# A change to a kernel

A Trainium2 kernel in raw Bass. Each change is traced through the code before it is run; then its result is given, and at the end why.

## The inputs

From the reference program:

~~~python
kernel_name = 'mk_cond_resid_d4_seqx_r4_663d24'
~~~

The reference program's inputs, by name, type and shape:

~~~text
x: float32 [32, 64, 512]
itok_B_0_7: int32 [32]
fside_8xS_0: float32 [8, 64]
itok_B_0_6: int32 [32]
itok_B_1_198: int32 [32]
L0_cond_weights: float32 [8, 64, 64]
L1_cond_Wg: float32 [512, 2048]
L1_cond_Wu: float32 [512, 2048]
L1_cond_Wd: float32 [2048, 512]
L1_cond_Ag: float32 [8, 512, 16]
L1_cond_Bg: float32 [8, 16, 2048]
L1_cond_Au: float32 [8, 512, 16]
L1_cond_Bu: float32 [8, 16, 2048]
L1_cond_Ad: float32 [8, 2048, 16]
L1_cond_Bd: float32 [8, 16, 512]
L2_cond_W: float32 [512, 512]
L2_cond_A: float32 [8, 16, 512]
L2_cond_Bm: float32 [8, 512, 16]
L2_cond_scalings: float32 [8]
L3_cond_weights: float32 [200, 64, 64]
~~~

## The kernel

This version passes the check below. Parts that the changes do not touch are left out, as marked.

~~~python
import concourse.bass as bass
from concourse import mybir
from contextlib import ExitStack
def conditioned_residual_stack(nc, x, idx_a, bias0, idx_b, idx_c, w0, wg, wu, wd, ag, bg, au, bu, ad, bd,
                               w2, a2, b2, scal2, w3, out):
    f32, r32, i32 = mybir.dt.float32, mybir.dt.float32r, mybir.dt.int32
    u32 = mybir.dt.uint32
    ALU = mybir.AluOpType
    ACT = mybir.ActivationFunctionType
    X = mybir.AxisListType.X
    SAMPLES, POS, FEAT = x.shape
    HIDDEN = wg.shape[1]
    ADAPTERS, _, RANK = ag.shape
    P = 128
    PAIRS = SAMPLES // 2
    GP = 4
    GROUPS = PAIRS // GP
    TOK = GP * P
    KT = FEAT // P
    FT = HIDDEN // P
    SLOTS = ADAPTERS * RANK
    T = GROUPS * FT
# ... lines 23 to 27 left out
    ds, ts = bass.ds, bass.ts
    ctx = ExitStack()
    with ctx:
        def sb(name, shape, dt=f32, stack=ctx):
            return stack.enter_context(nc.sbuf_tensor(name, shape, dt))
        def sem(name):
            return ctx.enter_context(nc.semaphore(name))
        bank = [ctx.enter_context(nc.psum_tensor(f"bank{i}", [P, 512], f32)) for i in range(8)]
        X1 = sb("X1", [P, PAIRS, FEAT])
        ident = sb("ident", [P, P])
# ... lines 38 to 47 stand in the diff
        DN = FEAT + SLOTS
        DMAS = 6
        stage = [sb(f"stage{s}", [P, GU + DN], f32, early) for s in range(2)]
        gu = [sb(f"gu{s}", [P, 2, 2, KT + 1, P], r32, early) for s in range(2)]
        s_wload = [sem(f"s_wload{s}") for s in range(2)]
        s_guh, s_gul, s_up = sem("s_guh"), sem("s_gul"), sem("s_up")
        def later(n, least):
            return not isinstance(n, int) or n >= least
        def load_weights(eng, f, s):
            g2 = stage[s][:, 0:GU].rearrange("p (j k f) -> p j k f", j=2, k=KT + 1)
            cols = ds(f * P, P)
            for j, (w, b) in enumerate(((wg, bg_rows), (wu, bu_rows))):
                eng.dma_start(g2[:, j, 0:KT, :], w.rearrange("(k p) f -> p k f", p=P)[:, :, cols]).then_inc(s_wload[s], 16)
                eng.dma_start(g2[:, j, KT, :], b[:, cols]).then_inc(s_wload[s], 16)
            eng.dma_start(stage[s][:, GU:GU + FEAT], wd[cols, :]).then_inc(s_wload[s], 16)
        def load_ad(eng, f, s):
            eng.dma_start(stage[s][:, GU + FEAT:GU + DN], ad_raw[:, ds(f, 1), :]).then_inc(s_wload[s], 16)
        def gu_high(act, t, s, n):
            act.wait_ge(s_wload[s], 16 * DMAS * (n + 1))
            if later(t, 2):
                act.wait_ge(s_up, t - 1)
            nc.scalar.activation(gu[s][:, 0, :, :, :].rearrange("p j k f -> p (j k f)"),
                                 stage[s][:, 0:GU], ACT.Copy).then_inc(s_guh, 1)
        def gu_low(dve, t, s):
            dve.wait_ge(s_guh, t + 1)
# ... lines 73 to 100 stand in the diff
        s_zero, s_tabh, s_tabl = sem("s_zero"), sem("s_tabh"), sem("s_tabl")
        s_xload = [sem(f"s_xload{p}") for p in range(GP)]
        s_xrest = sem("s_xrest")
        s_xkept = [sem(f"s_xkept{s}") for s in range(2)]
        s_w0 = [sem(f"s_w0_{s}") for s in range(2)]
        s_w3 = sem("s_w3")
# ... lines 107 to 113 stand in the diff
                for n, v in enumerate((idx_a, idx_b, idx_c)):
# ... lines 115 to 131 stand in the diff
            def _(pool):
                nc.gpsimd.iota(row_i[:, 0:1], [[0, 1]], base=0, channel_multiplier=1).then_inc(s_consts, 1)
                nc.gpsimd.iota(lane[:, :], [[0, PAIRS]], base=0, channel_multiplier=1).then_inc(s_consts, 1)
                nc.gpsimd.iota(napt[:, :], [[1, ADAPTERS]], base=0, channel_multiplier=0).then_inc(s_consts, 1)
                nc.gpsimd.memset(ident[:, :], 0.0).then_inc(s_pch, 1)
                pool.wait_ge(s_pch, 1)
# ... lines 138 to 155 left out
            def _(act):
                act.dma_start(scal[:, :], scal2.partition_broadcast(P)).then_inc(s_small, 16)
                with nc.allow_non_contiguous_dma(reason="512 values, once"):
                    for s in range(2):
                        act.dma_start(biasT[s * POS:(s + 1) * POS, :], bias0.rearrange("n d -> d n")).then_inc(s_small, 16)
                for j, a in enumerate((ag, au)):
# ... lines 162 to 167 stand in the diff
                    if later(p, 2):
                        act.wait_ge(s_l0, p - 1)
                    nc.scalar.activation(xh[s][:, 0, :], X1[:, ds(p, 1), :].rearrange("p a t -> p (a t)"), ACT.Copy).then_inc(s_xh, 1)
                    act.wait_ge(s_w0[s], 16 * (n + 1))
                    for h in range(2):
# ... lines 173 to 216 stand in the diff
                def link(ins):
                    chain[0] += 1
                    ins.then_inc(s_dch, 1)
                    dve.wait_ge(s_dch, chain[0])
                for s in range(2):
                    nc.vector.memset(w0bd[s][:, :, :].bitcast(f32), 0.0).then_inc(s_zero, 1)
# ... lines 223 to 236 left out
                def bias_and_masks():
# ... lines 238 to 253 left out
                def x_low(p, s):
                    dve.wait_ge(s_xh, p + 1)
                    nc.vector.tensor_tensor(xh[s][:, 1, :], X1[:, ds(p, 1), :].rearrange("p a t -> p (a t)"), xh[s][:, 0, :].bitcast(f32), ALU.subtract)
                    dve.wait_ge(s_w0h, p + 1)
                    for h in range(2):
                        rows = slice(h * POS, (h + 1) * POS)
# ... lines 260 to 466 stand in the diff
                                            ALU.subtract).then_inc(s_wdl, 1)
                def gated(t, s):
                    dve.wait_ge(s_up, t + 1)
                    dve.wait_ge(s_silu, t + 1)
                    nc.vector.tensor_tensor(hid[s][:, :], psUp[:, :], hid[s][:, :], ALU.mult).then_inc(s_hid, 1)
                def hid_low(t, s):
                    dve.wait_ge(s_hh, t + 1)
                    nc.vector.tensor_tensor(hs[s][:, 1, :], hid[s][:, :], hs[s][:, 0, :].bitcast(f32),
                                            ALU.subtract).then_inc(s_hl, 1)
# ... lines 476 to 484 left out
                def x2(g):
                    dve.wait_ge(s_lb, g + 1)
                    for j in range(GP):
                        dst = X1[:, ds(GP * g + j, 1), :].rearrange("p a f -> p (a f)")
                        last = nc.vector.tensor_tensor(dst, psD[j][:, :], dst, ALU.add)
                    last.then_inc(s_x2, 1)
                def step(t, s):
                    gu_low(dve, t, s)
# ... lines 493 to 512 stand in the diff
                def table_low(n):
                    dve.wait_ge(s_th, n + 1)
                    nc.vector.tensor_tensor(tab[n][0][:, 1, :], tab_bank[n][:, :], tab[n][0][:, 0, :].bitcast(f32),
                                            ALU.subtract).then_inc(s_tl, 1)
                for n in range(3):
                    table_low(n)
                ud_mask(GROUPS - 1)
                for n in range(3, TABS):
                    table_low(n)
# ... lines 522 to 543 stand in the diff
                    for j in range(GP):
                        for n, (a, b) in enumerate(((0, 0), (0, 1), (1, 0))):
                            nc.tensor.matmul(psD[j][:, :], hs[s][:, a, j * P:(j + 1) * P], wds[s][:, b, 0:FEAT],
                                             start=(first and n == 0), stop=False)
                    for n, (a, b) in enumerate(((0, 0), (0, 1), (1, 0))):
                        last = nc.tensor.matmul(psUd[:, :], wds[s][:, a, FEAT:DN], hs[s][:, b, :],
                                                start=(first and n == 0), stop=(final and n == 2))
                    last.then_inc(s_down, 1)
                def lora_down(g):
                    pe.wait_ge(s_udl, g + 1)
                    for j in range(GP):
                        for n, (a, b) in enumerate(((0, 0), (0, 1), (1, 0))):
# ... lines 556 to 585 stand in the diff
                        last = nc.tensor.transpose(tab_bank[n][:, k * P:(k + 1) * P], tab[n][1][k], ident[:, :])
                    last.then_inc(s_tt, 1)
                table(0)
                pe.wait_ge(s_silu, T)
                table(1)
                pe.wait_ge(s_tl, 1)
                table(2)
                down(T - 1, 1, final=True)
                pe.wait_ge(s_tl, 3)
# ... lines 595 to 601 stand in the diff
        x2s = [sb(f"x2s{s}", [P, 2, FEAT]) for s in range(2)]
        x2t = [sb(f"x2t{s}", [P, 2, KT, DUO], r32) for s in range(2)]
        u2 = sb("u2", [P, DUO])
        u2s = sb("u2s", [P, 2, DUO], r32)
        x3 = [[sb(f"x3_{s}_{q}", [P, FEAT]) for q in range(2)] for s in range(2)]
# ... lines 607 to 616 left out
        with nc.Block() as block:
            @block.sync
            def _(sp):
                def load(d, s):
                    sp.dma_start(x2s[s][:, :, :], X1[:, ds(2 * d, 2), :]).then_inc(c_x2[s], 16)
# ... lines 622 to 641 left out
            def _(act):
                def xt_high(d, s):
                    for q in range(2):
                        act.wait_ge(c_tr, 2 * d + q + 1)
                        if later(d, 2) and q == 0:
                            act.wait_ge(c_l2, 2 * d - 2)
                        nc.scalar.activation(x2t[s][:, 0, :, q * P:(q + 1) * P],
                                             pT[q][:, :].rearrange("p (k t) -> p k t", k=KT), ACT.Copy).then_inc(c_xh, 1)
                def u_high(d):
                    act.wait_ge(c_um, d + 1)
                    if later(d, 1):
                        act.wait_ge(c_l2, 2 * d)
                    nc.scalar.activation(u2s[:, 0, :], u2[:, :], ACT.Copy).then_inc(c_uh, 1)
                def x3_high(d, s):
                    for q in range(2):
# ... lines 657 to 660 left out
                        for h in range(2):
                            rows = slice(h * POS, (h + 1) * POS)
                            last = nc.scalar.activation(w3bd[q][rows, 0, rows], w3raw[rows, ds(2 * d + q, 1), :], ACT.Copy)
# ... lines 664 to 681 left out
            def _(dve):
                for q in range(2):
                    nc.vector.memset(w3bd[q][:, :, :].bitcast(f32), 0.0).then_inc(c_zero, 1)
                def xt_low(d, s):
                    for q in range(2):
                        dve.wait_ge(c_xh, 2 * d + q + 1)
                        nc.vector.tensor_tensor(x2t[s][:, 1, :, q * P:(q + 1) * P],
                                                pT[q][:, :].rearrange("p (k t) -> p k t", k=KT),
                                                x2t[s][:, 0, :, q * P:(q + 1) * P].bitcast(f32), ALU.subtract).then_inc(c_xl, 1)
                def u_mask(d):
# ... lines 692 to 747 left out
                def transposes(d, s, n):
                    pe.wait_ge(c_x2[s], 16 * (n + 1))
                    for q in range(2):
                        if later(d, 1):
                            pe.wait_ge(c_xl, 2 * d + q - 1)
                        for k in range(KT):
                            last = nc.tensor.transpose(pT[q][:, k * P:(k + 1) * P], x2s[s][:, q, k * P:(k + 1) * P], ident[:, :])
                        last.then_inc(c_tr, 1)
# ... lines 756 to 816 left out
def kernel(**inputs):
# ... lines 818 to 823 left out
    for name in _INS:
        a = _np.ascontiguousarray(inputs[name])
        arrays[f"in_{name}_dram"] = a
        args.append(nc.dram_tensor(f"in_{name}_dram", a.shape, _mybir.dt.from_np(a.dtype), kind="ExternalInput").ap())
    for i, (shape, dtype) in enumerate(_OUTS):
        dt = _mybir.dt.from_np(_np.dtype(dtype))
        args.append(nc.dram_tensor(f"out_{i}_dram", shape, dt, kind="ExternalOutput").ap())
# ... lines 831 to 833 left out
~~~

## The check

Each version is built for the chip and then run in the instruction-level simulator with its race detector on. The run must end, and the outputs must be finite and agree with the reference within bounds. A version can fail by a data race, a semaphore race, a deadlock, NaN or inf, wrong values, a read of memory that it has not written, or a refusal by the build. The simulator fills memory that was never written with NaN and refuses most reads of bytes that still belong to an earlier tile.

## Change 1, to the kernel above

~~~diff
--- before.py
+++ after.py
@@ -38,10 +38,12 @@
         mask1 = sb("mask1", [P, SAMPLES])
         mask2 = sb("mask2", [P, SAMPLES])
         w3raw = sb("w3raw", [P, PAIRS, POS])
-        XT = sb("XT", [P, 2, KT, PAIRS * P], r32)
+        assert GROUPS == 4
+        XT = sb("XT", [P, 2, KT, 2 * TOK], r32)
+        AGU = sb("AGU", [P, 2, 2, KT, SLOTS], r32)
         early = ExitStack()
         ctx.enter_context(early)
-        UT = sb("UT", [P, 2, 2, PAIRS * P], r32, early)
+        UT = sb("UT", [P, 2, 2, 2 * TOK], r32, early)
         ad_raw = sb("ad_raw", [P, FT, SLOTS], f32, early)
         BDS = sb("BDS", [P, 2, FEAT], r32, early)
         GU = 2 * (KT + 1) * P
@@ -73,28 +75,26 @@
             nc.vector.tensor_tensor(gu[s][:, 1, :, :, :].rearrange("p j k f -> p (j k f)"), stage[s][:, 0:GU],
                                     gu[s][:, 0, :, :, :].rearrange("p j k f -> p (j k f)").bitcast(f32),
                                     ALU.subtract).then_inc(s_gul, 1)
-        pa = ExitStack()
-        idx = sb("idx", [P, 3, SAMPLES], i32, pa)
-        idxf = sb("idxf", [P, 3, SAMPLES], f32, pa)
-        row_i = sb("row_i", [P, 2], i32, pa)
-        row_n = sb("row_n", [P, 1], f32, pa)
-        lane = sb("lane", [P, PAIRS], i32, pa)
-        offs = sb("offs", [P, 2, PAIRS], i32, pa)
-        scal = sb("scal", [P, ADAPTERS], f32, pa)
-        srow = sb("srow", [P, 1], f32, pa)
-        biasT = sb("biasT", [P, ADAPTERS], f32, pa)
-        napt = sb("napt", [P, ADAPTERS], i32, pa)
-        naptf = sb("naptf", [P, ADAPTERS], f32, pa)
-        beq = sb("beq", [P, PAIRS, ADAPTERS], f32, pa)
-        bias = sb("bias", [P, PAIRS], f32, pa)
-        agu_raw = sb("agu_raw", [P, 2, KT, SLOTS], f32, pa)
-        AGU = sb("AGU", [P, 2, 2, KT, SLOTS], r32, pa)
-        bd_raw = sb("bd_raw", [P, FEAT], f32, pa)
-        w0raw = sb("w0raw", [P, PAIRS, POS], f32, pa)
-        w0bd = [sb(f"w0bd{s}", [P, 2, P], r32, pa) for s in range(2)]
-        xh = [sb(f"xh{s}", [P, 2, FEAT], r32, pa) for s in range(2)]
-        x1s = [sb(f"x1s{s}", [P, FEAT], f32, pa) for s in range(2)]
-        ut = [sb(f"ut{j}", [P, TOK], f32, pa) for j in range(2)]
+        idx = sb("idx", [P, 3, SAMPLES], i32, early)
+        idxf = sb("idxf", [P, 3, SAMPLES], f32, early)
+        row_i = sb("row_i", [P, 2], i32, early)
+        row_n = sb("row_n", [P, 1], f32, early)
+        lane = sb("lane", [P, PAIRS], i32, early)
+        offs = sb("offs", [P, 2, PAIRS], i32, early)
+        scal = sb("scal", [P, ADAPTERS], f32, early)
+        srow = sb("srow", [P, 1], f32, early)
+        biasT = sb("biasT", [P, ADAPTERS], f32, early)
+        napt = sb("napt", [P, ADAPTERS], i32, early)
+        naptf = sb("naptf", [P, ADAPTERS], f32, early)
+        beq = sb("beq", [P, PAIRS, ADAPTERS], f32, early)
+        bias = sb("bias", [P, PAIRS], f32, early)
+        agu_raw = sb("agu_raw", [P, 2, KT, SLOTS], f32, early)
+        bd_raw = sb("bd_raw", [P, FEAT], f32, early)
+        w0raw = sb("w0raw", [P, PAIRS, POS], f32, early)
+        w0bd = [sb(f"w0bd{s}", [P, 2, P], r32, early) for s in range(2)]
+        xh = [sb(f"xh{s}", [P, 2, FEAT], r32, early) for s in range(2)]
+        x1s = [sb(f"x1s{s}", [P, FEAT], f32, early) for s in range(2)]
+        ut = [sb(f"ut{j}", [P, TOK], f32, early) for j in range(2)]
         s_idx, s_small, s_tab, s_tab2, s_dch, s_pch = (sem(n) for n in
             ("s_idx", "s_small", "s_tab", "s_tab2", "s_dch", "s_pch"))
         s_consts, s_ident, s_offs = sem("s_consts"), sem("s_ident"), sem("s_offs")
@@ -107,7 +107,30 @@
         s_xh, s_w0h, s_xsplit, s_l0, s_x1 = sem("s_xh"), sem("s_w0h"), sem("s_xsplit"), sem("s_l0"), sem("s_x1")
         s_tr, s_xth, s_xtl, s_u, s_um, s_uh, s_ul = (sem(n) for n in
             ("s_tr", "s_xth", "s_xtl", "s_u", "s_um", "s_uh", "s_ul"))
-        psL0, psT, psU = bank[0:2], bank[2:4], bank[4:6]
+        psL0, psT, psU, psA = bank[2:4], bank[4:6], bank[6:8], bank[7]
+        wds = [sb(f"wds{s}", [P, 2, DN], r32, early) for s in range(2)]
+        hid = [sb(f"hid{s}", [P, TOK], f32, early) for s in range(2)]
+        hs = [sb(f"hs{s}", [P, 2, TOK], r32, early) for s in range(2)]
+        udc = sb("udc", [P, TOK], f32, early)
+        uds = sb("uds", [P, 2, TOK], r32, early)
+        psG, psUp, psD, psUd = bank[0], bank[1], bank[2:6], bank[6]
+        s_wdh, s_wdl = sem("s_wdh"), sem("s_wdl")
+        s_gate, s_silu, s_hid, s_hh, s_hl, s_down = (sem(n) for n in
+            ("s_gate", "s_silu", "s_hid", "s_hh", "s_hl", "s_down"))
+        s_tt, s_th, s_tl = sem("s_tt"), sem("s_th"), sem("s_tl")
+        w2_raw = sb("w2_raw", [P, KT, FEAT], f32, early)
+        a2_raw = sb("a2_raw", [P, FEAT], f32, early)
+        b2_raw = sb("b2_raw", [P, KT, SLOTS], f32, early)
+        W2T = XT[:, :, :, 0:FEAT]
+        A2T = AGU[:, :, 0, :, :]
+        B2T = AGU[:, :, 1, :, :].rearrange("p a k f -> p a (k f)")
+        TABS = KT + 2
+        tab = [(W2T[:, :, n, :], [w2_raw[:, k, n * P:(n + 1) * P] for k in range(KT)]) for n in range(KT)]
+        tab.append((A2T.rearrange("p a k f -> p a (k f)"), [a2_raw[:, k * P:(k + 1) * P] for k in range(KT)]))
+        tab.append((B2T, [b2_raw[:, k, :] for k in range(KT)]))
+        tab_bank = [bank[7], bank[0], bank[7], bank[0], bank[1], bank[7]]
+        assert TOK == FEAT
+        s_udm, s_udh, s_udl, s_lb, s_x2 = (sem(n) for n in ("s_udm", "s_udh", "s_udl", "s_lb", "s_x2"))
         with nc.Block() as block:
             @block.sync
             def _(sp):
@@ -115,17 +138,47 @@
                     sp.dma_start(idx[:, n, :], v.partition_broadcast(P)).then_inc(s_idx, 16)
                 for p in range(GP):
                     sp.dma_start(X1[:, p, :], x_pairs[p * P:(p + 1) * P, :]).then_inc(s_xload[p], 16)
+                for s in range(2):
+                    load_weights(sp, s, s)
                 for g in range(1, GROUPS):
                     sp.dma_start(X1[:, g * GP:(g + 1) * GP, :],
                                  x_pairs[g * TOK:(g + 1) * TOK, :].rearrange("(a p) t -> p a t", p=P)).then_inc(s_xrest, 16)
-                for s in range(2):
-                    load_weights(sp, s, s)
                 def keep(p, s):
                     sp.wait_ge(s_x1, p + 1)
                     sp.dma_start(X1[:, ds(p, 1), :], x1s[s][:, :]).then_inc(s_xkept[s], 16)
-                with sp.Fori(0, PAIRS // 2) as i:
+                def load(t, f, s):
+                    sp.wait_ge(s_wdl, t - 1)
+                    sp.wait_ge(s_gul, t - 1)
+                    load_weights(sp, f, s)
+                    load_ad(sp, f, s)
+                def inner(t0, p0=None):
+                    if p0 is None:
+                        with sp.Fori(1, FT // 2) as i:
+                            for s in range(2):
+                                load(t0 + 2 * i + s, 2 * i + s, s)
+                        return
+                    load(t0 + 2, 2, 0)
+                    with sp.Fori(0, GP // 2) as i:
+                        for s in range(2):
+                            load(t0 + 3 + 2 * i + s, 3 + 2 * i + s, 1 - s)
+                            keep(p0 + 2 * i + s, s)
+                    load(t0 + GP + 3, GP + 3, 1)
+                    with sp.Fori(GP // 2 + 2, FT // 2) as i:
+                        for s in range(2):
+                            load(t0 + 2 * i + s, 2 * i + s, s)
+                for p in range(GP):
+                    keep(p, p % 2)
+                sp.wait_ge(s_tab2, 16 * (ADAPTERS + 1))
+                for s in range(2):
+                    load_ad(sp, s, s)
+                inner(0, GP)
+                with sp.Fori(1, GROUPS - 1) as g:
                     for s in range(2):
-                        keep(2 * i + s, s)
+                        load(FT * g + s, s, s)
+                    inner(FT * g, GP * g + GP)
+                for s in range(2):
+                    load(FT * (GROUPS - 1) + s, s, s)
+                inner(FT * (GROUPS - 1))
                 for s in range(2):
                     sp.wait_ge(s_xkept[s], 16 * PAIRS // 2)
             @block.gpsimd
@@ -162,6 +215,10 @@
                     for k in range(KT):
                         act.dma_start(agu_raw[:, j, k, :].rearrange("p (n r) -> p n r", n=ADAPTERS),
                                       a[:, k * P:(k + 1) * P, :].rearrange("n p r -> p n r")).then_inc(s_tab, 16)
+                for n in range(ADAPTERS):
+                    act.dma_start(ad_raw[:, :, n * RANK:(n + 1) * RANK],
+                                  ad[n].rearrange("(k p) r -> p k r", p=P)).then_inc(s_tab2, 16)
+                act.dma_start(bd_raw[:, :], bd.rearrange("n r f -> (n r) f")).then_inc(s_tab2, 16)
                 def x_high(p, s, n):
                     if not later(p, GP):
                         act.wait_ge(s_xload[p], 16)
@@ -173,44 +230,102 @@
                         last = nc.scalar.activation(w0bd[s][h * POS:(h + 1) * POS, 0, h * POS:(h + 1) * POS],
                                                     w0raw[h * POS:(h + 1) * POS, ds(p, 1), :], ACT.Copy)
                     last.then_inc(s_w0h, 1)
-                def xt_high(p, s):
+                def xt_high(p, col, bank):
                     act.wait_ge(s_tr, p + 1)
-                    nc.scalar.activation(XT[:, 0, :, ds(p * P, P)],
-                                         psT[s][:, :].rearrange("p (k t) -> p k t", k=KT), ACT.Copy).then_inc(s_xth, 1)
-                def u_high(g, j):
+                    nc.scalar.activation(XT[:, 0, :, ds(col, P)],
+                                         bank[:, :].rearrange("p (k t) -> p k t", k=KT), ACT.Copy).then_inc(s_xth, 1)
+                def u_high(g, c, j):
                     act.wait_ge(s_um, 2 * g + j + 1)
-                    nc.scalar.activation(UT[:, j, 0, ds(g * TOK, TOK)], ut[j][:, :], ACT.Copy).then_inc(s_uh, 1)
+                    nc.scalar.activation(UT[:, j, 0, ds(c, TOK)], ut[j][:, :], ACT.Copy).then_inc(s_uh, 1)
+                def wd_high(t, s):
+                    if later(t, 2):
+                        act.wait_ge(s_down, t - 1)
+                    nc.scalar.activation(wds[s][:, 0, :], stage[s][:, GU:GU + DN], ACT.Copy).then_inc(s_wdh, 1)
+                def silu(t, s):
+                    act.wait_ge(s_gate, t + 1)
+                    if later(t, 2):
+                        act.wait_ge(s_hl, t - 1)
+                    nc.scalar.activation(hid[s][:, :], psG[:, :], ACT.Silu).then_inc(s_silu, 1)
+                def hid_high(t, s):
+                    act.wait_ge(s_hid, t + 1)
+                    if later(t, 2):
+                        act.wait_ge(s_down, t - 1)
+                    nc.scalar.activation(hs[s][:, 0, :], hid[s][:, :], ACT.Copy).then_inc(s_hh, 1)
+                def step(t, s, n):
+                    gu_high(act, t, s, n)
+                    wd_high(t - 1, 1 - s)
+                    silu(t - 1, 1 - s)
+                def ud_high(g):
+                    act.wait_ge(s_udm, g + 1)
+                    if later(g, 1):
+                        act.wait_ge(s_lb, g)
+                    nc.scalar.activation(uds[:, 0, :], udc[:, :], ACT.Copy).then_inc(s_udh, 1)
+                def inner(t0, n0, g=None, cn=None):
+                    def plain(i, s):
+                        step(t0 + 2 * i + s, s, n0 + i)
+                        hid_high(t0 + 2 * i + s - 1, 1 - s)
+                    if g is not None:
+                        with act.Fori(1, 1 + GP // 2) as i:
+                            for s in range(2):
+                                p = GP * g + 2 * i + s - 2
+                                x_high(p, s, GP // 2 * g + i - 1)
+                                plain(i, s)
+                                xt_high(p, cn + (2 * i + s - 2) * P, psA)
+                        for s in range(2):
+                            plain(1 + GP // 2, s)
+                            u_high(g, cn, s)
+                    with act.Fori(1 if g is None else 2 + GP // 2, FT // 2) as i:
+                        for s in range(2):
+                            plain(i, s)
                 act.wait_ge(s_zero, 2)
                 x_high(0, 0, 0)
                 x_high(1, 1, 0)
                 act.wait_ge(s_tab, 16 * 2 * KT)
                 nc.scalar.activation(AGU[:, 0, :, :, :], agu_raw[:, :, :, :], ACT.Copy).then_inc(s_tabh, 1)
                 x_high(2, 0, 1)
-                xt_high(0, 0)
+                xt_high(0, 0, psT[0])
+                gu_high(act, 0, 0, 0)
                 x_high(3, 1, 1)
-                xt_high(1, 1)
-                for n in range(ADAPTERS):
-                    act.dma_start(ad_raw[:, :, n * RANK:(n + 1) * RANK],
-                                  ad[n].rearrange("(k p) r -> p k r", p=P)).then_inc(s_tab2, 16)
-                act.dma_start(bd_raw[:, :], bd.rearrange("n r f -> (n r) f")).then_inc(s_tab2, 16)
+                for p in range(1, GP):
+                    xt_high(p, p * P, psT[p % 2])
+                for j in range(2):
+                    u_high(0, 0, j)
+                gu_high(act, 1, 1, 0)
+                act.wait_ge(s_tab2, 16 * (ADAPTERS + 1))
+                nc.scalar.activation(BDS[:, 0, :], bd_raw[:, :], ACT.Copy).then_inc(s_tabh, 1)
                 act.wait_ge(s_xrest, 16 * (GROUPS - 1))
-                with act.Fori(1, GROUPS) as g:
-                    for j in range(GP):
-                        p = GP * g + j
-                        x_high(p, j % 2, (GP // 2) * g + j // 2)
-                        xt_high(p - 2, j % 2)
-                        if j >= 2:
-                            u_high(g - 1, j - 2)
-                act.wait_ge(s_tab2, 16 * (ADAPTERS + 1))
-                for s in range(2):
-                    load_ad(act, s, s)
-                nc.scalar.activation(BDS[:, 0, :], bd_raw[:, :], ACT.Copy).then_inc(s_tabh, 1)
-                xt_high(PAIRS - 2, 0)
-                xt_high(PAIRS - 1, 1)
-                gu_high(act, 0, 0, 0)
-                gu_high(act, 1, 1, 0)
-                u_high(GROUPS - 1, 0)
-                u_high(GROUPS - 1, 1)
+                wd_high(0, 0)
+                silu(0, 0)
+                hid_high(0, 0)
+                inner(0, 0, 1, TOK)
+                for raw, src in ((w2_raw, w2.rearrange("(k p) f -> p k f", p=P)), (a2_raw, a2.rearrange("n r f -> (n r) f"))):
+                    act.dma_start(raw[tuple(slice(None) for _ in raw.shape)], src).then_inc(s_tab, 16)
+                for k in range(KT):
+                    act.dma_start(b2_raw[:, k, :].rearrange("p (n r) -> p n r", n=ADAPTERS),
+                                  b2[:, k * P:(k + 1) * P, :].rearrange("n p r -> p n r")).then_inc(s_tab, 16)
+                def turn(g):
+                    t0, n0 = FT * g, FT // 2 * g
+                    step(t0, 0, n0)
+                    hid_high(t0 - 1, 1)
+                    ud_high(g - 1)
+                    step(t0 + 1, 1, n0)
+                    hid_high(t0, 0)
+                with act.Fori(1, GROUPS - 1) as g:
+                    turn(g)
+                    inner(FT * g, FT // 2 * g, g + 1, (g - 1) * TOK)
+                turn(GROUPS - 1)
+                inner(FT * (GROUPS - 1), FT // 2 * (GROUPS - 1))
+                wd_high(T - 1, 1)
+                silu(T - 1, 1)
+                hid_high(T - 1, 1)
+                def table_high(n):
+                    act.wait_ge(s_tt, n + 1)
+                    nc.scalar.activation(tab[n][0][:, 0, :], tab_bank[n][:, :], ACT.Copy).then_inc(s_th, 1)
+                for n in range(3):
+                    table_high(n)
+                ud_high(GROUPS - 1)
+                for n in range(3, TABS):
+                    table_high(n)
             @block.vector
             def _(dve):
                 chain = [0]
@@ -260,207 +375,29 @@
                         last = nc.vector.tensor_tensor(w0bd[s][rows, 1, rows], w0raw[rows, ds(p, 1), :].rearrange("p a d -> p (a d)"),
                                                        w0bd[s][rows, 0, rows].bitcast(f32), ALU.subtract)
                     last.then_inc(s_xsplit, 1)
-                def x1(p, s, n):
+                def x1(p, s, n, bank):
                     dve.wait_ge(s_l0, p + 1)
                     if later(p, 2):
                         dve.wait_ge(s_tr, p - 1)
                         dve.wait_ge(s_xkept[s], 16 * n)
-                    nc.vector.scalar_tensor_tensor(out=x1s[s][:, :], in0=psL0[s][:, :], scalar=bias[:, ds(p, 1)],
+                    nc.vector.scalar_tensor_tensor(out=x1s[s][:, :], in0=bank[:, :], scalar=bias[:, ds(p, 1)],
                                                    in1=X1[:, ds(p, 1), :].rearrange("p a t -> p (a t)"),
                                                    op0=ALU.add, op1=ALU.add).then_inc(s_x1, 1)
-                def xt_low(p, s):
+                def xt_low(p, col, bank):
                     dve.wait_ge(s_xth, p + 1)
-                    nc.vector.tensor_tensor(XT[:, 1, :, ds(p * P, P)],
-                                            psT[s][:, :].rearrange("p (k t) -> p k t", k=KT),
-                                            XT[:, 0, :, ds(p * P, P)].bitcast(f32), ALU.subtract).then_inc(s_xtl, 1)
-                def u_mask(g, j):
+                    nc.vector.tensor_tensor(XT[:, 1, :, ds(col, P)],
+                                            bank[:, :].rearrange("p (k t) -> p k t", k=KT),
+                                            XT[:, 0, :, ds(col, P)].bitcast(f32), ALU.subtract).then_inc(s_xtl, 1)
+                def u_mask(g, j, bank):
                     dve.wait_ge(s_u, 2 * g + j + 1)
                     nc.vector.tensor_tensor(ut[j][:, :].rearrange("p (b t) -> p b t", t=POS),
-                                            psU[j][:, :].rearrange("p (b t) -> p b t", t=POS),
+                                            bank[:, :].rearrange("p (b t) -> p b t", t=POS),
                                             mask1[:, ds(2 * GP * g, 2 * GP)].unsqueeze(2).to_broadcast([P, 2 * GP, POS]),
                                             ALU.mult).then_inc(s_um, 1)
-                def u_low(g, j):
+                def u_low(g, c, j):
                     dve.wait_ge(s_uh, 2 * g + j + 1)
-                    nc.vector.tensor_tensor(UT[:, j, 1, ds(g * TOK, TOK)], ut[j][:, :],
-                                            UT[:, j, 0, ds(g * TOK, TOK)].bitcast(f32), ALU.subtract).then_inc(s_ul, 1)
-                bias_and_masks()
-                x_low(0, 0)
-                x_low(1, 1)
-                x1(0, 0, 0)
-                dve.wait_ge(s_tabh, 1)
-                nc.vector.tensor_tensor(AGU[:, 1, :, :, :], agu_raw[:, :, :, :], AGU[:, 0, :, :, :].bitcast(f32),
-                                        ALU.subtract).then_inc(s_tabl, 1)
-                x_low(2, 0)
-                x1(1, 1, 0)
-                xt_low(0, 0)
-                x_low(3, 1)
-                x1(2, 0, 1)
-                xt_low(1, 1)
-                with dve.Fori(1, GROUPS) as g:
-                    for j in range(GP):
-                        p = GP * g + j
-                        x_low(p, j % 2)
-                        x1(p - 1, (j + 1) % 2, (GP // 2) * g + (j + 1) // 2 - 1)
-                        xt_low(p - 2, j % 2)
-                        if j >= 2:
-                            u_mask(g - 1, j - 2)
-                            u_low(g - 1, j - 2)
-                x1(PAIRS - 1, 1, PAIRS // 2 - 1)
-                dve.wait_ge(s_tabh, 2)
-                nc.vector.tensor_tensor(BDS[:, 1, :], bd_raw[:, :], BDS[:, 0, :].bitcast(f32), ALU.subtract)
-                xt_low(PAIRS - 2, 0)
-                xt_low(PAIRS - 1, 1)
-                gu_low(dve, 0, 0)
-                gu_low(dve, 1, 1)
-                for j in range(2):
-                    u_mask(GROUPS - 1, j)
-                    u_low(GROUPS - 1, j)
-            @block.tensor
-            def _(pe):
-                def layer0(p, s):
-                    pe.wait_ge(s_xsplit, p + 1)
-                    if later(p, 2):
-                        pe.wait_ge(s_x1, p - 1)
-                    for n, (a, b) in enumerate(((0, 0), (0, 1), (1, 0))):
-                        last = nc.tensor.matmul(psL0[s][:, :], w0bd[s][:, a, :], xh[s][:, b, :], start=(n == 0), stop=(n == 2))
-                    last.then_inc(s_l0, 1)
-                def transposes(p, s):
-                    pe.wait_ge(s_x1, p + 1)
-                    if later(p, 2):
-                        pe.wait_ge(s_xtl, p - 1)
-                    for k in range(KT):
-                        last = nc.tensor.transpose(psT[s][:, k * P:(k + 1) * P], x1s[s][:, k * P:(k + 1) * P], ident[:, :])
-                    last.then_inc(s_tr, 1)
-                def lora_in(g, j):
-                    pe.wait_ge(s_xtl, GP * g + GP)
-                    if later(g, 1):
-                        pe.wait_ge(s_um, 2 * g + j - 1)
-                    for k in range(KT):
-                        for n, (a, b) in enumerate(((0, 0), (0, 1), (1, 0))):
-                            last = nc.tensor.matmul(psU[j][:, :], AGU[:, a, j, k, :], XT[:, b, k, ds(g * TOK, TOK)],
-                                                    start=(k == 0 and n == 0), stop=(k == KT - 1 and n == 2))
-                    last.then_inc(s_u, 1)
-                layer0(0, 0)
-                pe.wait_ge(s_ident, 1)
-                for p in range(1, GP):
-                    layer0(p, p % 2)
-                    transposes(p - 1, (p - 1) % 2)
-                pe.wait_ge(s_tabl, 1)
-                def group(g):
-                    for j in range(GP):
-                        p = GP * g + j
-                        layer0(p, j % 2)
-                        transposes(p - 1, (j + 1) % 2)
-                        if j >= 2:
-                            lora_in(g - 1, j - 2)
-                group(1)
-                with pe.Fori(2, GROUPS) as g:
-                    group(g)
-                transposes(PAIRS - 1, 1)
-                lora_in(GROUPS - 1, 0)
-                lora_in(GROUPS - 1, 1)
-        pa.close()
-        left = ExitStack()
-        wds = [sb(f"wds{s}", [P, 2, DN], r32, left) for s in range(2)]
-        hid = [sb(f"hid{s}", [P, TOK], f32, left) for s in range(2)]
-        hs = [sb(f"hs{s}", [P, 2, TOK], r32, left) for s in range(2)]
-        udc = sb("udc", [P, TOK], f32, left)
-        uds = sb("uds", [P, 2, TOK], r32, left)
-        psG, psUp, psD, psUd = bank[0], bank[1], bank[2:6], bank[6]
-        s_wdh, s_wdl = sem("s_wdh"), sem("s_wdl")
-        s_gate, s_silu, s_hid, s_hh, s_hl, s_down = (sem(n) for n in
-            ("s_gate", "s_silu", "s_hid", "s_hh", "s_hl", "s_down"))
-        s_tt, s_th, s_tl = sem("s_tt"), sem("s_th"), sem("s_tl")
-        w2_raw = sb("w2_raw", [P, KT, FEAT], f32, left)
-        a2_raw = sb("a2_raw", [P, FEAT], f32, left)
-        b2_raw = sb("b2_raw", [P, KT, SLOTS], f32, left)
-        W2T = XT[:, :, :, 0:FEAT]
-        A2T = XT[:, :, 0, TOK:2 * TOK].rearrange("p a (k f) -> p a k f", k=KT)
-        B2T = XT[:, :, 1, TOK:2 * TOK]
-        TABS = KT + 2
-        tab = [(W2T[:, :, n, :], [w2_raw[:, k, n * P:(n + 1) * P] for k in range(KT)]) for n in range(KT)]
-        tab.append((XT[:, :, 0, TOK:2 * TOK], [a2_raw[:, k * P:(k + 1) * P] for k in range(KT)]))
-        tab.append((B2T, [b2_raw[:, k, :] for k in range(KT)]))
-        tab_bank = [bank[7], bank[0], bank[7], bank[0], bank[1], bank[7]]
-        assert 2 * TOK <= (GROUPS - 1) * TOK and TOK == FEAT
-        s_udm, s_udh, s_udl, s_lb, s_x2 = (sem(n) for n in ("s_udm", "s_udh", "s_udl", "s_lb", "s_x2"))
-        with nc.Block() as block:
-            @block.sync
-            def _(sp):
-                def load(f, s):
-                    load_weights(sp, f, s)
-                    load_ad(sp, f, s)
-                with sp.Fori(1, FT // 2) as i:
-                    for s in range(2):
-                        sp.wait_ge(s_wdl, 2 * i + s - 1)
-                        sp.wait_ge(s_gul, 2 * i + s - 1)
-                        load(2 * i + s, s)
-                with sp.Fori(1, GROUPS) as g:
-                    with sp.Fori(0, FT // 2) as i:
-                        for s in range(2):
-                            sp.wait_ge(s_wdl, FT * g + 2 * i + s - 1)
-                            sp.wait_ge(s_gul, FT * g + 2 * i + s - 1)
-                            load(2 * i + s, s)
-            @block.scalar
-            def _(act):
-                for raw, src in ((w2_raw, w2.rearrange("(k p) f -> p k f", p=P)), (a2_raw, a2.rearrange("n r f -> (n r) f"))):
-                    act.dma_start(raw[tuple(slice(None) for _ in raw.shape)], src).then_inc(s_tab, 16)
-                for k in range(KT):
-                    act.dma_start(b2_raw[:, k, :].rearrange("p (n r) -> p n r", n=ADAPTERS),
-                                  b2[:, k * P:(k + 1) * P, :].rearrange("n p r -> p n r")).then_inc(s_tab, 16)
-                def wd_high(t, s):
-                    if later(t, 2):
-                        act.wait_ge(s_down, t - 1)
-                    nc.scalar.activation(wds[s][:, 0, :], stage[s][:, GU:GU + DN], ACT.Copy).then_inc(s_wdh, 1)
-                def silu(t, s):
-                    act.wait_ge(s_gate, t + 1)
-                    if later(t, 2):
-                        act.wait_ge(s_hl, t - 1)
-                    nc.scalar.activation(hid[s][:, :], psG[:, :], ACT.Silu).then_inc(s_silu, 1)
-                def hid_high(t, s):
-                    act.wait_ge(s_hid, t + 1)
-                    if later(t, 2):
-                        act.wait_ge(s_down, t - 1)
-                    nc.scalar.activation(hs[s][:, 0, :], hid[s][:, :], ACT.Copy).then_inc(s_hh, 1)
-                def step(t, s, n):
-                    gu_high(act, t, s, n)
-                    wd_high(t - 1, 1 - s)
-                    silu(t - 1, 1 - s)
-                def ud_high(g):
-                    act.wait_ge(s_udm, g + 1)
-                    if later(g, 1):
-                        act.wait_ge(s_lb, g)
-                    nc.scalar.activation(uds[:, 0, :], udc[:, :], ACT.Copy).then_inc(s_udh, 1)
-                def inner(t0, n0):
-                    with act.Fori(1, FT // 2) as i:
-                        for s in range(2):
-                            step(t0 + 2 * i + s, s, n0 + i)
-                            hid_high(t0 + 2 * i + s - 1, 1 - s)
-                wd_high(0, 0)
-                silu(0, 0)
-                hid_high(0, 0)
-                inner(0, 0)
-                with act.Fori(1, GROUPS) as g:
-                    t0, n0 = FT * g, FT // 2 * g
-                    step(t0, 0, n0)
-                    hid_high(t0 - 1, 1)
-                    ud_high(g - 1)
-                    step(t0 + 1, 1, n0)
-                    hid_high(t0, 0)
-                    inner(t0, n0)
-                wd_high(T - 1, 1)
-                silu(T - 1, 1)
-                hid_high(T - 1, 1)
-                def table_high(n):
-                    act.wait_ge(s_tt, n + 1)
-                    nc.scalar.activation(tab[n][0][:, 0, :], tab_bank[n][:, :], ACT.Copy).then_inc(s_th, 1)
-                for n in range(3):
-                    table_high(n)
-                ud_high(GROUPS - 1)
-                for n in range(3, TABS):
-                    table_high(n)
-            @block.vector
-            def _(dve):
+                    nc.vector.tensor_tensor(UT[:, j, 1, ds(c, TOK)], ut[j][:, :],
+                                            UT[:, j, 0, ds(c, TOK)].bitcast(f32), ALU.subtract).then_inc(s_ul, 1)
                 def wd_low(t, s):
                     dve.wait_ge(s_wdh, t + 1)
                     nc.vector.tensor_tensor(wds[s][:, 1, :], stage[s][:, GU:GU + DN], wds[s][:, 0, :].bitcast(f32),
@@ -493,20 +430,59 @@
                     wd_low(t - 1, 1 - s)
                     gated(t - 1, 1 - s)
                     hid_low(t - 1, 1 - s)
-                def inner(t0):
-                    with dve.Fori(1, FT // 2) as i:
+                def inner(t0, g=None, cn=None):
+                    if g is not None:
+                        with dve.Fori(1, 1 + GP // 2) as i:
+                            for s in range(2):
+                                p = GP * g + 2 * i + s - 2
+                                x_low(p, s)
+                                step(t0 + 2 * i + s, s)
+                                x1(p, s, GP // 2 * g + i - 1, psA)
+                                xt_low(p, cn + (2 * i + s - 2) * P, psA)
+                        for s in range(2):
+                            step(t0 + GP + 2 + s, s)
+                            u_mask(g, s, psA)
+                            u_low(g, cn, s)
+                    with dve.Fori(1 if g is None else 2 + GP // 2, FT // 2) as i:
                         for s in range(2):
                             step(t0 + 2 * i + s, s)
-                wd_low(0, 0)
-                gated(0, 0)
-                hid_low(0, 0)
-                inner(0)
-                with dve.Fori(1, GROUPS) as g:
+                def turn(g):
                     step(FT * g, 0)
                     ud_mask(g - 1)
                     step(FT * g + 1, 1)
                     x2(g - 1)
-                    inner(FT * g)
+                bias_and_masks()
+                x_low(0, 0)
+                x_low(1, 1)
+                x1(0, 0, 0, psL0[0])
+                x1(1, 1, 0, psL0[1])
+                dve.wait_ge(s_tabh, 1)
+                nc.vector.tensor_tensor(AGU[:, 1, :, :, :], agu_raw[:, :, :, :], AGU[:, 0, :, :, :].bitcast(f32),
+                                        ALU.subtract).then_inc(s_tabl, 1)
+                x_low(2, 0)
+                xt_low(0, 0, psT[0])
+                x1(2, 0, 1, psL0[0])
+                x_low(3, 1)
+                xt_low(1, P, psT[1])
+                x1(3, 1, 1, psL0[1])
+                gu_low(dve, 0, 0)
+                for p in range(2, GP):
+                    xt_low(p, p * P, psT[p % 2])
+                for j in range(2):
+                    u_mask(0, j, psU[j])
+                    u_low(0, 0, j)
+                gu_low(dve, 1, 1)
+                dve.wait_ge(s_tabh, 2)
+                nc.vector.tensor_tensor(BDS[:, 1, :], bd_raw[:, :], BDS[:, 0, :].bitcast(f32), ALU.subtract).then_inc(s_tabl, 1)
+                wd_low(0, 0)
+                gated(0, 0)
+                hid_low(0, 0)
+                inner(0, 1, TOK)
+                with dve.Fori(1, GROUPS - 1) as g:
+                    turn(g)
+                    inner(FT * g, g + 1, (g - 1) * TOK)
+                turn(GROUPS - 1)
+                inner(FT * (GROUPS - 1))
                 wd_low(T - 1, 1)
                 gated(T - 1, 1)
                 hid_low(T - 1, 1)
@@ -522,22 +498,48 @@
                 x2(GROUPS - 1)
             @block.tensor
             def _(pe):
-                def half(j, t, s, g, psum, done):
-                    for k in range(KT + 1):
+                def layer0(p, s, bank):
+                    pe.wait_ge(s_xsplit, p + 1)
+                    if bank is psA:
+                        pe.wait_ge(s_xtl, p)
+                    elif p >= 2:
+                        pe.wait_ge(s_x1, p - 1)
+                    for n, (a, b) in enumerate(((0, 0), (0, 1), (1, 0))):
+                        last = nc.tensor.matmul(bank[:, :], w0bd[s][:, a, :], xh[s][:, b, :], start=(n == 0), stop=(n == 2))
+                    last.then_inc(s_l0, 1)
+                def transposes(p, s, bank):
+                    pe.wait_ge(s_x1, p + 1)
+                    if bank is not psA and p >= 2:
+                        pe.wait_ge(s_xtl, p - 1)
+                    for k in range(KT):
+                        last = nc.tensor.transpose(bank[:, k * P:(k + 1) * P], x1s[s][:, k * P:(k + 1) * P], ident[:, :])
+                    last.then_inc(s_tr, 1)
+                def lora_in(g, c, j, bank):
+                    pe.wait_ge(s_xtl, GP * g + GP)
+                    if bank is psA and j == 1:
+                        pe.wait_ge(s_um, 2 * g + j)
+                    for k in range(KT):
                         for n, (a, b) in enumerate(((0, 0), (0, 1), (1, 0))):
-                            src = XT[:, b, k, ds(g * TOK, TOK)] if k < KT else UT[:, j, b, ds(g * TOK, TOK)]
+                            last = nc.tensor.matmul(bank[:, :], AGU[:, a, j, k, :], XT[:, b, k, ds(c, TOK)],
+                                                    start=(k == 0 and n == 0), stop=(k == KT - 1 and n == 2))
+                    last.then_inc(s_u, 1)
+                def half(j, s, c, psum, done, ks=range(KT + 1)):
+                    for k in ks:
+                        for n, (a, b) in enumerate(((0, 0), (0, 1), (1, 0))):
+                            src = XT[:, b, k, ds(c, TOK)] if k < KT else UT[:, j, b, ds(c, TOK)]
                             last = nc.tensor.matmul(psum[:, :], gu[s][:, a, j, k, :], src,
                                                     start=(k == 0 and n == 0), stop=(k == KT and n == 2))
-                    last.then_inc(done, 1)
-                def gate(t, s, g):
+                    if KT in ks:
+                        last.then_inc(done, 1)
+                def gate(t, s, c):
                     pe.wait_ge(s_gul, t + 1)
                     if later(t, 1):
                         pe.wait_ge(s_silu, t)
-                    half(0, t, s, g, psG, s_gate)
-                def up(t, s, g):
+                    half(0, s, c, psG, s_gate)
+                def up(t, s, c):
                     if later(t, 1):
                         pe.wait_ge(s_hid, t)
-                    half(1, t, s, g, psUp, s_up)
+                    half(1, s, c, psUp, s_up)
                 def down(t, s, first=False, final=False):
                     pe.wait_ge(s_hl, t + 1)
                     pe.wait_ge(s_wdl, t + 1)
@@ -556,30 +558,66 @@
                             last = nc.tensor.matmul(psD[j][:, :], uds[:, a, j * P:(j + 1) * P], BDS[:, b, :],
                                                     start=False, stop=(n == 2))
                     last.then_inc(s_lb, 1)
-                def inner(t0, g):
-                    with pe.Fori(1, FT // 2) as i:
+                def inner(t0, c, g=None, cn=None):
+                    def plain(i):
                         for s in range(2):
                             t = t0 + 2 * i + s
-                            gate(t, s, g)
-                            up(t, s, g)
+                            gate(t, s, c)
+                            up(t, s, c)
                             down(t - 1, 1 - s)
-                gate(0, 0, 0)
-                up(0, 0, 0)
+                    if g is not None:
+                        with pe.Fori(1, 1 + GP // 2) as i:
+                            for s in range(2):
+                                t, p = t0 + 2 * i + s, GP * g + 2 * i + s - 2
+                                gate(t, s, c)
+                                layer0(p, s, psA)
+                                up(t, s, c)
+                                transposes(p, s, psA)
+                                down(t - 1, 1 - s)
+                        for s in range(2):
+                            t = t0 + GP + 2 + s
+                            gate(t, s, c)
+                            lora_in(g, cn, s, psA)
+                            up(t, s, c)
+                            down(t - 1, 1 - s)
+                    with pe.Fori(1 if g is None else 2 + GP // 2, FT // 2) as i:
+                        plain(i)
+                def turn(g, c):
+                    t0 = FT * g
+                    pe.wait_ge(s_ul, 2 * g + 2)
+                    gate(t0, 0, c)
+                    down(t0 - 1, 1, final=True)
+                    up(t0, 0, c)
+                    gate(t0 + 1, 1, c)
+                    lora_down(g - 1)
+                    up(t0 + 1, 1, c)
+                    pe.wait_ge(s_x2, g)
+                    down(t0, 0, first=True)
+                layer0(0, 0, psL0[0])
+                pe.wait_ge(s_ident, 1)
+                for p in range(1, GP):
+                    layer0(p, p % 2, psL0[p % 2])
+                    transposes(p - 1, (p - 1) % 2, psT[(p - 1) % 2])
+                transposes(GP - 1, 1, psT[1])
+                pe.wait_ge(s_tabl, 1)
+                for j in range(2):
+                    lora_in(0, 0, j, psU[j])
+                pe.wait_ge(s_gul, 1)
+                half(0, 0, 0, psG, s_gate, range(KT))
+                half(1, 0, 0, psUp, s_up, range(KT))
+                pe.wait_ge(s_ul, 2)
+                half(0, 0, 0, psG, s_gate, [KT])
+                half(1, 0, 0, psUp, s_up, [KT])
                 gate(1, 1, 0)
                 up(1, 1, 0)
                 down(0, 0, first=True)
-                inner(0, 0)
-                with pe.Fori(1, GROUPS) as g:
-                    t0 = FT * g
-                    gate(t0, 0, g)
-                    down(t0 - 1, 1, final=True)
-                    up(t0, 0, g)
-                    gate(t0 + 1, 1, g)
-                    lora_down(g - 1)
-                    up(t0 + 1, 1, g)
-                    pe.wait_ge(s_x2, g)
-                    down(t0, 0, first=True)
-                    inner(t0, g)
+                inner(0, 0, 1, TOK)
+                pe.wait_ge(s_tabl, 2)
+                with pe.Fori(1, GROUPS - 1) as g:
+                    turn(g, 2 * TOK - g * TOK)
+                    inner(FT * g, 2 * TOK - g * TOK, g + 1, (g - 1) * TOK)
+                turn(GROUPS - 1, TOK)
+                inner(FT * (GROUPS - 1), TOK)
                 pe.wait_ge(s_tab, 16 * (2 * KT + 2 + KT))
                 def table(n):
                     for k in range(KT):
@@ -595,7 +633,6 @@
                 for n in range(3, TABS):
                     table(n)
                 lora_down(GROUPS - 1)
-        left.close()
         early.close()
         DUO = 2 * P
         DUOS = PAIRS // 2
~~~

### Trace

1. The hunks in order.
- Hunk 38: `XT` and `UT` shrink to `2 * TOK` columns; `AGU` moves to the outer context; `assert GROUPS == 4`.
- Hunk 73: the `pa` buffers move to `early`.
- Hunk 107: `psL0` becomes banks 2-3, `psT` 4-5, `psU` 6-7, `psA` bank 7; the buffers of the old second block are allocated here; `A2T` and `B2T` go into `AGU`.
- Hunk 115 (sync): `load_weights` moves ahead of the `s_xrest` loads; `keep` and the `load` calls interleave; `load_ad(sp, s, s)` now sits behind four keeps.
- Hunk 162/173 (scalar): the `s_tab2` DMAs move earlier; `gu_high(act, 0, 0, 0)` goes between `x_high(2, 0, 1)` and `x_high(3, 1, 1)`; both phases merge.
- Hunk 260 to 512 (vector) and 522 to 585 (tensor): the same merge; groups 1 to 3 go through `psA`.
- Hunk 595: `left.close()` goes.

2. Sizes. `TOK == FEAT` with `TOK = 4 * 128` gives FEAT 512 and KT 4; a pair fills 128 rows, so POS is 64. With the asserted GROUPS of 4, PAIRS is 16 and SAMPLES is 32. `bd_raw` takes all (n r) rows into 128 partitions, so SLOTS is 128. "512 values" for `biasT` gives ADAPTERS 8.

3. Does the merged allocation fit? Per partition, the old second phase held the long-lived part with XT at 65536 and UT at 32768 bytes, plus 40960 bytes of `left` buffers. The new version saves 32768 on XT and 16384 on UT, keeps those 40960, and adds AGU at 8192 and the other former `pa` buffers. The latter are agu_raw 4096, bd_raw 2048, w0raw 4096, w0bd 2048, xh 8192, x1s 4096, ut 4096 and about 1680 of small ones, 30352 in all. Net: 38544 added against 49152 saved, so the new peak is 10608 bytes below the old second-phase peak. The space question closes on that difference.

4. Are the two column halves reused safely? Group 0 sits at column 0 and group 1 at 512. Group 2 is written with `cn = (g - 1) * TOK` = 0 at g=1, and group 3 at 512 at g=2. The tensor side reads `2 * TOK - g * TOK`: 512 at g=1, 0 at g=2, then `turn(GROUPS - 1, TOK)` reads 512. These agree. The overwrite of column 0 by `xt_high(8, ...)` waits on `s_tr`, which PE increments after all group-0 gates and ups; the Trainium skill's TensorE page says matmuls complete in program order. No early overwrite there.

5. How many increments does `gu_high(act, 0, 0, 0)` need? Its line is `act.wait_ge(s_wload[s], 16 * DMAS * (n + 1))` with `DMAS = 6` and n=0, so 96. `load_weights` issues two DMAs for each of two j, then one for `wd`: five, worth 80. The sixth is the one in `load_ad`. The wait is therefore met only after `load_ad(…, 0, 0)`.

6. Who now issues that sixth DMA? The old scalar queue had `load_ad(act, s, s)` ahead of its own `gu_high`; both lines are gone from there. The new one is on sync:
`for p in range(GP): keep(p, p % 2)`
`sp.wait_ge(s_tab2, 16 * (ADAPTERS + 1))`
`load_ad(sp, s, s)`.
The `inner(0, GP)` loads come later still. `keep(p, s)` begins with `sp.wait_ge(s_x1, p + 1)`, so `keep(3, 1)` holds sync until `s_x1` is 4. `s_tab2` itself closes: scalar issues its nine DMAs before its first `x_high`, giving 144.

7. Can `s_x1` reach 4 while scalar stands at that wait? By hand from the start:
- Scalar: `x_high(0)`, `x_high(1)`, AGU copy, `x_high(2, 0, 1)`, `xt_high(0, 0, psT[0])`, then `gu_high(act, 0, 0, 0)`. At this point `s_xh` is 3 and `s_xth` is 1.
- Vector: `x_low(0)`, `x_low(1)`, `x1(0)`, `x1(1)`, AGU low, `x_low(2)`, `xt_low(0)`, `x1(2, 0, 1, ...)`. The last needs `s_l0` at 3, `s_tr` at 1 and `s_xkept[0]` at 16, all reachable because `keep(0)` has run. `s_x1` becomes 3. Then `x_low(3, 1)` waits `s_xh` at 4.
- Tensor: `layer0(0)` to `layer0(2)` and `transposes(0)`, `transposes(1)` run; `layer0(3)` waits `s_xsplit` at 4, which is incremented at the end of `x_low(3, 1)`.
- Sync: keeps 0, 1 and 2 pass at `s_x1` 1, 2 and 3; `keep(3, 1)` waits for 4.

8. Does another path raise `s_xh` to 4? Its increment is in `x_high`, and the fourth call is `x_high(3, 1, 1)`, directly behind `gu_high(act, 0, 0, 0)` on the same scalar queue. The wait in `gu_high` precedes it, so it is not reached. The cycle is: scalar at `s_wload[0]` 80 of 96; sync at `s_x1` 3 of 4; vector at `s_xh` 3 of 4; tensor at `s_xsplit` 3 of 4. None can move.

9. Could an unseen line supply the missing 16? Some gpsimd lines are left out. The old flow already made exactly six increments per stage from printed code before this same wait, and the later waits step by 96 per refill, so an extra increment would have let the old waits pass early. The hunks show no gpsimd change.

10. Is there an earlier fault before the stall? In the prefix, `x_high(2)` waits `s_l0` at 1 before rewriting `xh[0]`. `x1(2)` waits `s_tr` and `s_xkept` before rewriting `x1s[0]`. `layer0(2)` waits `s_x1` at 1 before reusing bank 2. `xt_high(0)` waits `s_tr`, and `xt_low(0)` waits `s_xth`, around bank 4. The keep DMA overwrites `X1` for pair p only after `s_x1` is p+1, which follows `x_low(p)` and `x1(p)`. Banks 0, 1, 6 and 7 are untouched so far. Nothing unordered turns up here.

11. The later places, briefly. `psA` is passed from `layer0` to `x1`, to `transposes`, to `xt_high`/`xt_low` with `s_xtl` awaited before the next `layer0`, so its reuse from pair to pair within a group is ordered. `table(0)` on bank 7 comes after `turn(GROUPS - 1, TOK)` has waited `s_ul` at 8, which follows the last `u_mask`. `A2T` and `B2T` overwrite `AGU` only after the last `lora_in`. These hold, but they lie beyond the stall.

12. Weighing: a single fault is found, and it does not depend on timing, since every schedule reaches the four-way wait of step 8. The forecast is a deadlock: scalar waits for the adapter load of stage 0, which sync queues behind pair 3's keep, and pair 3's split sits behind that scalar wait.

Verdict before the run: it deadlocks (chance of passing: 3 in 100).

### Result

The version deadlocked.

~~~text
DeadlockException: Deadlock detected!
simulate(): machine quiescent with 10 timeline(s) still parked — deadlock:
  Core 0: DVE waits for ACT, ACT waits for SP, SP waits for DVE.
  The program has branches, so an instruction said to be still to come may never run.
  Core 0: DVE is stuck at I-1292 (TensorTensor, kernel.py:371): s_xh (Sem127) is 3 and must be >= 4. ACT I-636 (Activation, kernel.py:227) would add 1, but comes 2 instructions after I-633, where ACT is stuck; 4 more instructions would add to it.
  Core 0: ACT is stuck at I-633 (Activation, kernel.py:71): s_wload0 (Sem100) is 80 and must be >= 96. SP I-81 (DMACopy, kernel.py:66) would add 16, but comes 1 instruction after I-79, where SP is stuck; 54 more instructions would add to it.
  Core 0: SP is stuck at I-79 (DMACopy, kernel.py:148): s_x1 (Sem131) is 3 and must be >= 4. DVE I-1301 (TensorScalarPtr, kernel.py:383) would add 1, but comes 5 instructions after I-1292, where DVE is stuck; 4 more instructions would add to it.
  Core 0: PE is stuck at I-1976 (EventSemaphore, just before kernel.py:508): s_xsplit (Sem129) is 3 and must be >= 4. DVE I-1295 (TensorTensor, kernel.py:375) would add 1, but comes 2 inst
~~~

## Trying a fix

Steps 5 to 8 already found this fault: ACT I-633 sees `s_wload0` at 80 of 96, SP I-79 sees `s_x1` at 3 of 4, DVE I-1292 sees `s_xh` at 3 of 4. The `load_ad` pair must precede the keeps. Also, the final `x2` lost the block end that ordered keeps 14 and 15.

~~~diff
--- before.py
+++ after.py
@@ -167,9 +167,9 @@
                         for s in range(2):
                             load(t0 + 2 * i + s, 2 * i + s, s)
-                for p in range(GP):
-                    keep(p, p % 2)
                 sp.wait_ge(s_tab2, 16 * (ADAPTERS + 1))
                 for s in range(2):
                     load_ad(sp, s, s)
+                for p in range(GP):
+                    keep(p, p % 2)
                 inner(0, GP)
                 with sp.Fori(1, GROUPS - 1) as g:
@@ -496,4 +496,6 @@
                 for n in range(3, TABS):
                     table_low(n)
+                for s in range(2):
+                    dve.wait_ge(s_xkept[s], 16 * PAIRS // 2)
                 x2(GROUPS - 1)
             @block.tensor
~~~

Scalar issues the nine `s_tab2` DMAs before any wait on sync's keeps, so sync reaches both `load_ad` calls and `s_wload` reaches 96. The final `x2` reads pairs 12 to 15, while `x1(15)` proves only the keeps up to 13; eight keeps per slot satisfy the new wait for 128. No buffer or increment is added. The remaining risk is a later fault of the merged phases, or one in left-out lines. Chance of passing: 83 in 100.

The patched version passed the check.

The pass confirms that moving `load_ad` cures the stall (no chip run). "The `load_ad` pair must precede the keeps" is too strong: only `keep(3, 1)` waits for the blocked fourth `s_x1`. Holding all four behind `s_tab2` gives up their early issue. The `s_xkept` waits add order already present: sync's loads behind keep 15 use the same 16 engines, and the `gu_high` waits need their full counts. No run tested that hunk alone.

## Why change 1 failed

The rule comes from the code's waits: the last DMA that a threshold counts may not queue behind work that needs something the waiter has queued behind its wait. Before the change, `load_ad(act, s, s)` stood on scalar's own queue ahead of `gu_high`. The Trainium skill's debugging page names unsatisfiable semaphore waits as a cause of hangs, and a chip would hang too (not run). Its DMA page says that an increment lands after every earlier write from its engine; with the full counts of the later loads on all 16 engines, that already orders keeps 14 and 15.

The trace in hindsight. Steps 5 to 8 decided it, apart from the size of the cycle.

False: step 8, "The cycle is: scalar … sync … vector … tensor", repeated in step 12 as "the four-way wait". The cycle has three members, DVE, ACT and SP. Tensor is a bystander, since `x_low(3, 1)` waits for scalar before anything of tensor's.

The space sum recounts: 40960, 30352, 38544 and 10608 bytes. Step 9 touched the left-out gpsimd lines; the reported 80 settles that they add nothing to `s_wload[0]` before the stall. Step 11's later `psA` and `AGU` claims were not reached by the failing run; the patched version, which differs in the order of sync's `load_ad` and keeps and in the waits before the final `x2`, ran them without a report.

To carry over. When DMAs that a semaphore threshold counts are moved, within a queue or to another one, or when the wait for that threshold is moved, count which DMAs make up the threshold, then check that no wait ahead of the last one on each issuing queue depends on work queued behind the threshold's wait.
